# A change to a kernel

A Trainium2 kernel in raw Bass. Each change is traced through the code before it is run; then its result is given, and at the end why.

## The inputs

From the reference program:

~~~python
kernel_name = 'mk_early_fusion_d1_tok_img256_r4_6adcf0'
~~~

The reference program's inputs, by name, type and shape:

~~~text
x: float32 [128, 3, 128, 128]
txt: float32 [128, 32, 64]
L0_tok_ln_p1_g: float32 [3072]
L0_tok_ln_p1_b: float32 [3072]
L0_tok_W_patch: float32 [3072, 64]
L0_tok_b_patch: float32 [64]
L0_tok_ln_p2_g: float32 [64]
L0_tok_ln_p2_b: float32 [64]
L0_tok_cls: float32 [1, 1, 64]
L0_tok_pos: float32 [1, 17, 64]
L0_tok_attn_ln_g: float32 [4, 64]
L0_tok_attn_ln_b: float32 [4, 64]
L0_tok_Wqkv: float32 [4, 64, 768]
L0_tok_Wo: float32 [4, 256, 64]
L0_tok_bo: float32 [4, 64]
L0_tok_ff_ln_g: float32 [4, 64]
L0_tok_ff_ln_b: float32 [4, 64]
L0_tok_W1: float32 [4, 64, 128]
L0_tok_b1: float32 [4, 128]
L0_tok_W2: float32 [4, 128, 64]
L0_tok_b2: float32 [4, 64]
L0_tok_ln_f_g: float32 [64]
L0_tok_ln_f_b: float32 [64]
L0_ffn_W_gat: float32 [64, 16]
L0_ffn_att_src: float32 [4, 4]
L0_ffn_att_dst: float32 [4, 4]
L0_ffn_b_gat: float32 [16]
L0_ffn_ln_gamma: float32 [16]
L0_ffn_ln_beta: float32 [16]
L0_ffn_W1: float32 [4, 64, 128]
L0_ffn_b1: float32 [4, 128]
L0_ffn_W2: float32 [4, 128, 64]
L0_ffn_b2: float32 [4, 64]
L0_ffn_edge_index: int32 [2, 262144]
~~~

## The kernel

This version passes the check below. Parts that the changes do not touch are left out, as marked.

~~~python
from contextlib import ExitStack
import concourse.bass as bass
from concourse import mybir
F32 = mybir.dt.float32
I32 = mybir.dt.int32
U32 = mybir.dt.uint32
BF16 = mybir.dt.bfloat16
ALU = mybir.AluOpType
ACT = mybir.ActivationFunctionType
AX = mybir.AxisListType
B = 128
IMG = 128
PATCH = 32
GRID = IMG // PATCH
CH = 3
PD = CH * PATCH * PATCH
D = 64
NV = GRID * GRID + 1
NTXT = 32
NF = NV + NTXT
LAYERS = 4
HEADS = 4
DH = 64
MLP = 128
EXPERTS = 4
# ... lines 26 to 32 left out
    def __init__(self, eng, sem, per_round, round_no, before=0):
        self.eng, self.sem, self.per_round, self.round_no, self.n = eng, sem, per_round, round_no, 0
        self.before = before
    def step(self, ins):
        ins.then_inc(self.sem, 1)
        self.n += 1
    def settle(self):
        self.eng.wait_ge(self.sem, self.round_no * self.per_round + (self.before + self.n))
    def close(self):
        assert self.n == self.per_round, self.n
def wait_apart(eng, sem, value, passed):
    eng.wait_ge(sem, value)
    eng.sem_inc(passed, 1)
def spread(ap, at, count):
    shape = list(ap.shape)
    shape.insert(at, count)
    return ap.unsqueeze(at).to_broadcast(shape)
# ... lines 50 to 56 left out
    def sb(name, shape, dt=F32):
        return ctx.enter_context(nc.sbuf_tensor(name, shape, dt))
    def ps(name, shape, dt=F32):
        return ctx.enter_context(nc.psum_tensor(name, shape, dt))
    def sem(name):
        sems.append(nc.alloc_semaphore(name))
        return sems[-1]
    return sb, ps, sem
def block_masks(pool, done, images, tokens, left, right):
    n = 0
    for mask, scale in ((left, 1.0), (right, MASK)):
# ... lines 68 to 74 left out
        pool.affine_select(out=used, in_=used, compare_op=ALU.is_ge, fill=0.0, base=tokens,
                           pattern=pattern, channel_multiplier=-tokens).then_inc(done, 1)
        pool.wait_ge(done, n + 3)
        pool.affine_select(out=used, in_=used, compare_op=ALU.is_ge, fill=0.0, base=-1,
                           pattern=[[0, reps], [-1, images * tokens]], channel_multiplier=tokens).then_inc(done, 1)
# ... lines 80 to 104 left out
def embed_and_sort(nc, x, ln1_g, ln1_b, W, b_patch, ln2_g, ln2_b, cls, pos, tokens, edge_index, keys_sorted,
                   count_i, last_counts):
    GI = 16
# ... lines 108 to 112 left out
    PT = NG * GP // 128
# ... lines 114 to 119 left out
    with ExitStack() as ctx:
        sb, ps, sem = tools(nc, ctx)
# ... lines 122 to 139 left out
        half = sb("half_e", [128, PT])
# ... lines 141 to 183 left out
        stored = sem("e_stored")
# ... lines 185 to 201 left out
        def _(sync):
# ... lines 203 to 207 left out
            for n, row in enumerate((b_patch, ln2_g, ln2_b)):
                sync.dma_start(rows[:, n, :], row.partition_broadcast(128)).then_inc(params_in, 16)
            for b in range(128 // NP):
                sync.dma_start(posP[b * NP:(b + 1) * NP, :], pos[0, 1:NV, :]).then_inc(params_in, 16)
# ... lines 212 to 214 left out
            sync.dma_start(tok_view[:, 0, :], cls_all[:]).then_inc(stored, 16)
            sync.wait_ge(out_ready, 1)
            for t in range(PT):
                images = slice(t * (128 // NP), (t + 1) * (128 // NP))
                sync.dma_start(tok_view[images, 1:NV, :], y2[:, t, :]).then_inc(stored, 16)
            sync.wait_ge(stored, 16 * (1 + PT))
        @block.gpsimd
        def _(pool):
# ... lines 223 to 225 left out
            pool.memset(half[:], -0.5).then_inc(consts_set, 1)
# ... lines 227 to 234 left out
            with pool.Fori(0, 2) as n:
                pool.wait_ge(var_ready, n + 1)
                pool.tensor_tensor(stat[:, 2, :], stat[:, 1, :], half[:], ALU.pow).then_inc(rstd_ready, 1)
        @block.scalar
        def _(act):
            def load(g, s, nth):
                act.wait_ge(pix_used[s], 2 * nth)
                for c in range(CH):
                    for gy in range(GRID):
                        to = pix[s][c * PATCH:(c + 1) * PATCH, :].rearrange("i (b gy x) -> i b gy x", b=GI, gy=GRID)
# ... lines 245 to 247 left out
            for s in two:
                act.sem_inc(pix_used[s], 2)
            act.sem_inc(squares_used, 1)
            for s in two:
                load(s, s, 1)
            def pair(m, more):
                for s in two:
# ... lines 255 to 258 left out
                    act.sem_inc(pix_used[s], 1)
# ... lines 260 to 267 left out
        def _(pe):
# ... lines 269 to 277 left out
            for s in two:
                pe.sem_inc(acc_read[s], 1)
            with pe.Fori(0, NG // 2) as m:
                for s in two:
# ... lines 282 to 293 left out
                    pe.sem_inc(squares_used, 1)
# ... lines 295 to 309 left out
        def _(dve):
# ... lines 311 to 319 left out
            dve.reduce_sum(w_sum[:, 0, :], w_bias[:].rearrange("p n d -> p d n"), AX.X).then_inc(w_ready, 1)
            dve.reduce_sum(w_sum[:, 1, :], w_ext[:, :, 0:D].rearrange("p n d -> p d n"), AX.X).then_inc(w_ready, 1)
# ... lines 322 to 335 left out
            dve.reduce_sum(count[:, 0:1], work[:], AX.X).then_inc(counted, 1)
# ... lines 337 to 356 left out
            dve.tensor_tensor(const[:], aux[:, 0, :], rows[:, 0, :], ALU.add).then_inc(w_here, 1)
# ... lines 358 to 360 left out
            for s in two:
                dve.sem_inc(hot_used[s], 1)
            dve.sem_inc(sort_chain, 1)
            def sort_round(r):
                c = Chain(dve, sort_chain, 3, r, before=1)
                c.settle()
                dve.sem_inc(passed, 1)
# ... lines 368 to 398 left out
            dve.tensor_scalar(var, tot, 1.0 / D, EPS, ALU.mult, ALU.add).then_inc(var_ready, 1)
# ... lines 400 to 404 left out
            dve.tensor_tensor(y[:], y2[:], spread(rows[:, 2, :], 1, PT), ALU.add).then_inc(y_ready, 1)
            dve.wait_ge(y_ready, 1)
            dve.tensor_tensor(y2[:], y[:], spread(posP[:], 1, PT), ALU.add).then_inc(out_ready, 1)
# ... lines 408 to 414 left out
                                      ALU.is_equal).then_inc(hot_ready[q], 1)
            dve.wait_ge(hist_ready, 1)
# ... lines 417 to 432 stand in the diff
        sb, ps, sem = tools(nc, ctx)
        X = sb("X", [T, TILES, D])
        wqkv = sb("wqkv", [D, 3 * HD])
        wo = sb("wo", [128, HD // 128, D])
# ... lines 437 to 449 stand in the diff
        stat = [sb(f"stat_v{s}", [T, 3, NT]) for s in subs]
        hT = [sb(f"hT_v{s}", [D, C]) for s in subs]
        qz = [sb(f"qz_v{s}", [128, HEADS, C]) for s in subs]
        kT = [sb(f"kT_v{s}", [128, 2, C]) for s in subs]
        v = [sb(f"v_v{s}", [T, NT, HD]) for s in subs]
        P = [sb(f"P_v{s}", [T, NT * HEADS, T]) for s in subs]
        mx = [sb(f"mx_v{s}", [T, 2, NT * HEADS]) for s in subs]
        pT = [sb(f"pT_v{s}", [T, NT, HEADS * T]) for s in subs]
        oT = [sb(f"oT_v{s}", [128, 2, C]) for s in subs]
        act1 = [sb(f"act1_v{s}", [MLP, C]) for s in subs]
        xf = sb("xf", [T, TILES, D])
        yf = sb("yf", [T, TILES, D])
        fstat = sb("fstat", [T, 3, TILES])
        fhalf = sb("fhalf", [T, TILES])
        psum = ps("psum_v", [128, 8, 512])
        tokens_in = sem("v_tokens_in")
# ... lines 466 to 471 stand in the diff
        rstd_ready = [sem(f"v_rstd{s}") for s in subs]
        xh_ready = [sem(f"v_xh{s}") for s in subs]
# ... lines 474 to 493 left out
        dve_passed = sem("v_dve_passed")
# ... lines 495 to 497 left out
        stored = sem("v_stored")
        block = ctx.enter_context(nc.Block())
        def bank(s, n):
            return psum[:, SUBS * 2 * s + n, :]
        def banks(s, n):
            return psum[:, SUBS * 2 * s + n:SUBS * 2 * s + n + 2, :]
        def tiles(c, s):
# ... lines 505 to 516 stand in the diff
                sync.dma_start(wqkv[:], Wqkv[one].rearrange("l k n -> (l k) n")).then_inc(weights_in, 16)
                sync.dma_start(wo[:], Wo[one].rearrange("l (c k) n -> (l k) c n", k=128)).then_inc(weights_in, 16)
                sync.dma_start(w1[:], W1[one].rearrange("l k n -> (l k) n")).then_inc(weights_in, 16)
# ... lines 520 to 544 stand in the diff
                    pool.tensor_tensor(stat[s][:, 2, :], stat[s][:, 1, :], half[:], ALU.pow)\
# ... lines 546 to 552 stand in the diff
                act.wait_ge(weights_in, 16 * NW * (l + 1))
                with act.Fori(0, CHUNKS) as c:
                    r = l * CHUNKS + c
                    for s in subs:
                        act.wait_ge(t_ready[s], 2 * r + 1)
                        act.activation(hT[s][:], bank(s, 3)[0:D, 0:C], ACT.Identity,
                                       bias=gains[:, 1:2], scale=gains[:, 0:1]).then_inc(hT_ready[s], 1)
                    for s in subs:
                        act.wait_ge(qk_ready[s], r + 1)
                        q = bank(s, 0)[:, 0:2 * C].rearrange("p (h c) -> p h c", h=2)
                        act.activation(qz[s][0:DH, 0:HEADS:2, :], q[0:DH], ACT.Copy).then_inc(qk_out[s], 1)
                        act.activation(qz[s][DH:128, 1:HEADS:2, :], q[DH:128], ACT.Copy).then_inc(qk_out[s], 1)
# ... lines 565 to 569 left out
                    for s in subs:
                        act.wait_ge(pT_ready[s], r + 1)
                        act.activation(pT[s][:], banks(s, 2)[0:T, :, 0:HEADS * T], ACT.Copy).then_inc(pT_out[s], 1)
                    for s in subs:
                        act.wait_ge(o_ready[s], r + 1)
                        act.activation(oT[s][:], bank(s, 0)[:, 0:2 * C].rearrange("p (h c) -> p h c", h=2),
                                       ACT.Copy).then_inc(o_out[s], 1)
                    for s in subs:
                        act.wait_ge(t_ready[s], 2 * r + 2)
                        act.activation(hT[s][:], bank(s, 3)[0:D, 0:C], ACT.Identity,
                                       bias=gains[:, 3:4], scale=gains[:, 2:3]).then_inc(hT_ready[s], 1)
                    for s in subs:
                        act.wait_ge(h1_ready[s], r + 1)
                        act.activation(act1[s][:], bank(s, 2)[:, 0:C], ACT.Gelu, bias=b1c[:]).then_inc(gelu_ready[s], 1)
# ... lines 584 to 590 stand in the diff
                    r = l * CHUNKS + c
                    def transposed(s, nth):
                        wait_apart(pe, xh_ready[s], 2 * r + nth, pe_passed)
                        for t in range(NT):
                            last = pe.transpose(bank(s, 3)[0:D, t * T:(t + 1) * T], xh[s][:, t, :], ident[:])
# ... lines 596 to 598 left out
                    for s in subs:
                        pe.wait_ge(hT_ready[s], 2 * r + 1)
                        for m in range(4):
                            last = pe.matmul(bank(s, m // 2)[:, (m % 2) * C:(m % 2 + 1) * C],
                                             wqkv[:, m * 128:(m + 1) * 128], hT[s][:], start=True, stop=True)
                        last.then_inc(qk_ready[s], 1)
                        for t in range(NT):
                            last = pe.matmul(bank(s, 2)[0:T, t * HD:(t + 1) * HD], hT[s][:, t * T:(t + 1) * T],
                                             wqkv[:, 2 * HD:3 * HD], start=True, stop=True)
                        last.then_inc(v_ready[s], 1)
                    for s in subs:
# ... lines 610 to 617 stand in the diff
                                                 kT[s][:, h // 2, at], start=False, stop=(h == HEADS - 1),
                                                 skip_group_check=True)
                        last.then_inc(s_ready[s], 1)
                    for s in subs:
                        pe.wait_ge(p_ready[s], r + 1)
                        pe.wait_ge(v_out[s], r + 1)
                        for t in range(NT):
                            for h in range(HEADS):
                                last = pe.transpose(bank(s, 2 + t)[0:T, h * T:(h + 1) * T],
                                                    P[s][:, t * HEADS + h, :], ident[:])
                        last.then_inc(pT_ready[s], 1)
                    for s in subs:
                        pe.wait_ge(pT_out[s], r + 1)
                        for t in range(NT):
                            for h in range(HEADS):
                                to = bank(s, 0)[DH * (h % 2):DH * (h % 2) + DH,
                                                (h // 2) * C + t * T:(h // 2) * C + (t + 1) * T]
                                last = pe.matmul(to, v[s][:, t, h * DH:(h + 1) * DH],
                                                 pT[s][:, t, h * T:(h + 1) * T], start=True, stop=True)
                        last.then_inc(o_ready[s], 1)
                    for s in subs:
# ... lines 639 to 648 stand in the diff
                    for s in subs:
                        pe.wait_ge(hT_ready[s], 2 * r + 2)
                        pe.matmul(bank(s, 2)[:, 0:C], w1[:], hT[s][:], start=True, stop=True)\
                            .then_inc(h1_ready[s], 1)
                    for s in subs:
# ... lines 654 to 661 stand in the diff
            for s in subs:
# ... lines 663 to 671 stand in the diff
                    def normalise(nth):
                        total, var, rstd = (lambda s: stat[s][:, 0, :]), (lambda s: stat[s][:, 1, :]), \
                            (lambda s: stat[s][:, 2, :])
                        for s in subs:
                            if nth == 2:
                                ch[s].settle()
                                dve.sem_inc(dve_passed, 1)
                            ch[s].step(dve.reduce_sum(total(s), X[:, tiles(c, s), :], AX.X))
# ... lines 680 to 686 left out
                        for s in subs:
                            ch[s].settle()
                            ch[s].step(dve.reduce_sum(total(s), xh[s][:], AX.X))
                        for s in subs:
                            ch[s].settle()
                            dve.tensor_scalar(var(s), total(s), 1.0 / D, EPS, ALU.mult, ALU.add)\
                                .then_inc(var_ready[s], 1)
                        for s in subs:
# ... lines 695 to 700 stand in the diff
                        dve.tensor_copy(v[s][:].rearrange("p t n -> p (t n)"), bank(s, 2)[0:T, :])\
                            .then_inc(v_out[s], 1)
                    scores = [banks(s, 0)[0:T, :, 0:HEADS * T].rearrange("p t (h k) -> p t h k", h=HEADS)
                              for s in subs]
                    for s in subs:
                        dve.wait_ge(s_ready[s], r + 1)
                        ch[s].step(dve.reduce_max(mx[s][:, 0, :].rearrange("p (t h) -> p t h", t=NT),
                                                  scores[s], AX.X))
# ... lines 709 to 713 left out
                    for s in subs:
                        dve.wait_ge(exped[s], r + 1)
                        ch[s].step(dve.reduce_sum(mx[s][:, 0, :], P[s][:], AX.X))
                    for s in subs:
                        ch[s].settle()
                        ch[s].step(dve.reciprocal(mx[s][:, 1, :], mx[s][:, 0, :]))
                    for s in subs:
                        ch[s].settle()
# ... lines 722 to 733 stand in the diff
                            bank(s, 1)[0:T, NT * D:2 * NT * D].rearrange("p (t d) -> p t d", t=NT), ALU.add))
                    for s in subs:
                        ch[s].settle()
                    ch[0].close()
                    ch[1].close()
                dve.sem_inc(layer_done, 1)
# ... lines 740 to 749 left out
            dve.tensor_scalar(var, total, 1.0 / D, EPS, ALU.mult, ALU.add).then_inc(fvar, 1)
# ... lines 751 to 756 left out
            dve.tensor_tensor(xf[:], yf[:], spread(rows[:, 1, :], 1, TILES), ALU.add).then_inc(out_ready, 1)
def fuse_and_expert(nc, fused, gat_w, W1, b1, W2, b2, hidden, gat_h, expert_out):
    IPT = 2
    T = IPT * NF
    NT = 2
    C = NT * T
    TILES = B // IPT
    SUBS = 2
    ROUNDS = TILES // (NT * SUBS)
    EH = 2 * D
    STEPS = 14
    subs = range(SUBS)
    with ExitStack() as ctx:
        sb, ps, sem = tools(nc, ctx)
        H = sb("H", [T, TILES, D])
        wg = sb("wg", [D, GF])
# ... lines 773 to 780 stand in the diff
        half = sb("half_f", [T, NT])
        xr = [sb(f"xr_f{s}", [T, NT, D]) for s in subs]
        xc = [sb(f"xc_f{s}", [T, NT, D]) for s in subs]
# ... lines 784 to 786 left out
        hT = [sb(f"hT_f{s}", [D, C]) for s in subs]
        P = [sb(f"P_f{s}", [T, NT, T]) for s in subs]
        mx = [sb(f"mx_f{s}", [T, 2, NT]) for s in subs]
        pT = [sb(f"pT_f{s}", [T, C]) for s in subs]
        act1 = [sb(f"act1_f{s}", [EH, EXPERTS, C]) for s in subs]
        gh = [sb(f"gh_f{s}", [T, NT, GF]) for s in subs]
        eo = [sb(f"eo_f{s}", [T, NT, EXPERTS * D]) for s in subs]
# ... lines 794 to 800 stand in the diff
        xh_ready = [sem(f"f_xh{s}") for s in subs]
        t_ready = [sem(f"f_t{s}") for s in subs]
        hT_ready = [sem(f"f_hT{s}") for s in subs]
# ... lines 804 to 815 left out
        eo_out = [sem(f"f_eo_out{s}") for s in subs]
# ... lines 817 to 821 left out
        dve_passed = sem("f_dve_passed")
        block = ctx.enter_context(nc.Block())
        def bank(s, n):
            return psum[:, 4 * s + n, :]
        def tiles(r, s):
            return bass.ds((r * SUBS + s) * NT, NT)
        N_LOADS = 16 * (1 + 4 + EXPERTS)
        @block.sync
        def _(sync):
            sync.dma_start(H[:], fused.rearrange("(n p) d -> p n d", p=T)).then_inc(loaded, 16)
            sync.dma_start(wg[:], gat_w).then_inc(loaded, 16)
            sync.dma_start(w1[:], W1.rearrange("e k n -> k e n")).then_inc(loaded, 16)
# ... lines 834 to 841 stand in the diff
                for s in subs:
                    sync.wait_ge(gh_out[s], r + 1)
                    sync.dma_start(gat_view[:, tiles(r, s), :], gh[s][:]).then_inc(gh_stored[s], 16)
                    sync.wait_ge(eo_out[s], r + 1)
                    sync.dma_start(eo_view[:, tiles(r, s), :], eo[s][:]).then_inc(eo_stored[s], 16)
# ... lines 847 to 850 left out
                sync.wait_ge(gh_stored[s], 16 * (ROUNDS + 1))
                sync.wait_ge(eo_stored[s], 16 * (ROUNDS + 1))
        @block.gpsimd
# ... lines 854 to 871 stand in the diff
            with act.Fori(0, ROUNDS) as r:
                for s in subs:
                    act.wait_ge(t_ready[s], 2 * r + 1)
                    act.activation(hT[s][:], bank(s, 3)[0:D, 0:C], ACT.Copy).then_inc(hT_ready[s], 1)
# ... lines 876 to 878 left out
                for s in subs:
                    act.wait_ge(pT_ready[s], r + 1)
                    act.activation(pT[s][:], bank(s, 1)[0:T, 0:C], ACT.Copy).then_inc(pT_out[s], 1)
                for s in subs:
                    act.wait_ge(t_ready[s], 2 * r + 2)
                    act.activation(hT[s][:], bank(s, 3)[0:D, 0:C], ACT.Copy).then_inc(hT_ready[s], 1)
                for s in subs:
                    act.wait_ge(h1_ready[s], r + 1)
                    for e in range(EXPERTS):
                        last = act.activation(act1[s][:, e, :], bank(s, e // 2)[:, (e % 2) * C:(e % 2 + 1) * C],
                                              ACT.Gelu, bias=b1c[:, e:e + 1])
                    last.then_inc(gelu_ready[s], 1)
# ... lines 891 to 896 stand in the diff
                    wait_apart(pe, xh_ready[s], 2 * r + nth, pe_passed)
                    for t in range(NT):
                        last = pe.transpose(bank(s, 3)[0:D, t * T:(t + 1) * T], xh[s][:, t, :], ident[:])
                    last.then_inc(t_ready[s], 1)
                for s in subs:
# ... lines 902 to 908 stand in the diff
                        last = pe.matmul(bank(s, 0)[0:T, at], hT[s][:, at], hT[s][:, at],
                                         start=False, stop=(t == NT - 1), skip_group_check=True)
                    last.then_inc(s_ready[s], 1)
                for s in subs:
                    pe.wait_ge(p_ready[s], r + 1)
                    for t in range(NT):
                        last = pe.transpose(bank(s, 1)[0:T, t * T:(t + 1) * T], P[s][:, t, :], ident[:])
# ... lines 916 to 924 left out
                for s in subs:
                    pe.wait_ge(hT_ready[s], 2 * r + 2)
                    for e in range(EXPERTS):
                        last = pe.matmul(bank(s, e // 2)[:, (e % 2) * C:(e % 2 + 1) * C], w1[:, e, :], hT[s][:],
                                         start=True, stop=True)
                    last.then_inc(h1_ready[s], 1)
                    for t in range(NT):
                        last = pe.matmul(bank(s, 3)[0:T, C + t * GF:C + (t + 1) * GF],
                                         hT[s][:, t * T:(t + 1) * T], wg[:], start=True, stop=True)
                    last.then_inc(gat_ready[s], 1)
                for s in subs:
# ... lines 936 to 949 stand in the diff
                dve.sem_inc(eo_stored[s], 16)
            with dve.Fori(0, ROUNDS) as r:
                ch = [Chain(dve, chain[s], STEPS, r) for s in subs]
                def normalise(nth):
# ... lines 954 to 972 left out
                    for s in subs:
                        dve.wait_ge(rstd_ready[s], 2 * r + nth)
# ... lines 975 to 1004 left out
                for s in subs:
                    ch[s].step(dve.tensor_copy(H[:, tiles(r, s), :], xr[s][:]))
                for s in subs:
                    dve.wait_ge(gat_ready[s], r + 1)
                    dve.wait_ge(gh_stored[s], 16 * (r + 1))
                    dve.tensor_copy(gh[s][:], bank(s, 3)[0:T, C:C + NT * GF].rearrange("p (n d) -> p n d", n=NT))\
                        .then_inc(gh_out[s], 1)
# ... lines 1012 to 1019 stand in the diff
            dve.sem_inc(h_done, 1)
def route_edges(nc, keys_sorted, count_i, last_counts, gat_h, att_src, att_dst, src_table, agg):
    TF = GF + GH
    BT = 4
    SUBS = 2
    ROUNDS = COLS // (BT * SUBS)
    STRIDE = 7
    WIN = 3 * STRIDE
# ... lines 1028 to 1034 left out
    subs = range(SUBS)
    with ExitStack() as ctx:
        sb, ps, sem = tools(nc, ctx)
# ... lines 1038 to 1120 left out
        def turned_psum(s, wide):
            bank = (2 if wide else 5) * 512
# ... lines 1123 to 1132 left out
        def _(sync):
# ... lines 1134 to 1141 left out
            sync.dma_start(last_row[:], src_table[NODES - 1].partition_broadcast(128)).then_inc(last_in, 16)
        @block.gpsimd
        def _(pool):
# ... lines 1145 to 1156 left out
            for s in subs:
                pool.sem_inc(src_taken[s], 1)
            def gather(r):
                for s in subs:
                    pool.wait_ge(src_taken[s], r + 1)
                    pool.sem_inc(passed, 1)
                    pool.tensor_copy(node4[s][:], source[:, columns(r, s)]).then_inc(copied[s], 1)
                    pool.wait_ge(copied[s], r + 1)
                    pool.sem_inc(passed, 1)
# ... lines 1166 to 1172 left out
        def _(act):
# ... lines 1174 to 1177 left out
            for s in subs:
                act.sem_inc(batch_used[s], 1)
# ... lines 1180 to 1198 left out
        def _(pe):
            pe.wait_ge(decoded, 1)
            count = pe.value_load(count_i[0:1, 0:1], min_val=0, max_val=COLS)
            def path(wide):
# ... lines 1203 to 1242 left out
                first = None if wide else start_of(pe, 0)
# ... lines 1244 to 1253 left out
        def _(dve):
# ... lines 1255 to 1276 left out
            dve.reduce_max(ends[:, 0, 0, :], empty[:].rearrange(per_round, r=ROUNDS), AX.X).then_inc(ends_ready, 1)
# ... lines 1278 to 1280 left out
            dve.reduce_max(ends[:, 0, 1, :], empty[:].rearrange(per_round, r=ROUNDS), AX.X).then_inc(ends_ready, 1)
# ... lines 1282 to 1289 left out
            dve.reduce_sum(a_src, split(prod[:]), AX.X).then_inc(rows_ready, 1)
            dve.wait_ge(rows_ready, 1)
            dve.reduce_max(top[:, 0, :], a_src.rearrange("p t h -> p h t"), AX.X).then_inc(top_ready, 1)
# ... lines 1293 to 1322 left out
            dve.sem_inc(decoded, 1)
# ... lines 1324 to 1346 left out
            dve.tensor_tensor(dense[:, :, 0:GF], dense[:, :, 0:GF], prod[:], ALU.add).then_inc(dense_ready, 1)
            dve.tensor_tensor(dense[:, :, GF:TF], z[:, 0, :, :], z[:, 1, :, :], ALU.add).then_inc(dense_ready, 1)
            dve.wait_ge(dense_ready, 2)
            count = dve.value_load(count_i[0:1, 0:1], min_val=0, max_val=COLS)
            def path(wide):
# ... lines 1352 to 1355 left out
                def batches(r):
                    start = None if wide else start_of(dve, r)
                    c = [Chain(dve, chain[s], 6, r) for s in subs]
                    tokens = iota_f[:, 0:NF] if wide else iota_f[:, bass.ds(start * STRIDE, WIN)]
# ... lines 1360 to 1414 left out
                for s in subs:
                    one_hot(s, 0)
                    dve.sem_inc(batch_ready[s], 1)
                edge_rounds(dve, count, batches)
                dve.wait_ge(sums_ready, 1)
                if wide:
                    for n, at in enumerate((slice(0, HALF), slice(HALF, NF))):
                        size = (at.stop - at.start) * TF
                        dve.tensor_tensor(agg[:, at, :],
                                          psum[:, n * 512:n * 512 + size].rearrange("p (t f) -> p t f", f=TF),
                                          dense[:, at, :], ALU.add).then_inc(sums_read, 1)
                    dve.wait_ge(sums_read, 2)
                else:
                    dve.tensor_copy(agg[:], dense[:]).then_inc(sums_read, 1)
                    for n in range(STARTS):
                        at = slice(n * STRIDE, n * STRIDE + WIN)
                        dve.wait_ge(sums_read, n + 1)
                        dve.tensor_tensor(agg[:, at, :], agg[:, at, :],
                                          psum[:, n * 512:n * 512 + WIN * TF].rearrange("p (t f) -> p t f", f=TF),
                                          ALU.add).then_inc(sums_read, 1)
                    dve.wait_ge(sums_read, STARTS + 1)
            both_paths(dve, path)
def mix_experts(nc, agg, hidden, expert_out, b_gat, gamma, beta, out):
    TF = GF + GH
    with ExitStack() as ctx:
        sb, ps, sem = tools(nc, ctx)
        hid = sb("hid", [128, NF, D])
        eo = sb("eo_m", [128, NF, EXPERTS * D])
# ... lines 1443 to 1448 left out
        half = sb("half_m", [128, NF])
# ... lines 1450 to 1464 left out
        stored = sem("m_stored")
# ... lines 1466 to 1468 left out
        def _(sync):
            for n, row in enumerate((b_gat, gamma, beta)):
                sync.dma_start(rows[:, n, :], row.partition_broadcast(128)).then_inc(rows_in, 16)
            sync.dma_start(hid[:], by_node(hidden)).then_inc(hid_in, 16)
            sync.dma_start(eo[:], by_node(expert_out)).then_inc(eo_in, 16)
            sync.wait_ge(out_ready, 1)
            sync.dma_start(out, hid[:]).then_inc(stored, 16)
            sync.wait_ge(stored, 16)
        @block.gpsimd
        def _(pool):
            pool.memset(half[:], -0.5).then_inc(half_set, 1)
            pool.wait_ge(half_set, 1)
            pool.wait_ge(var_ready, 1)
            pool.tensor_tensor(stat[:, 2, :], stat[:, 1, :], half[:], ALU.pow).then_inc(rstd_ready, 1)
# ... lines 1483 to 1487 left out
        def _(dve):
# ... lines 1489 to 1503 left out
            dve.tensor_scalar(var, total, 1.0 / GF, EPS, ALU.mult, ALU.add).then_inc(var_ready, 1)
# ... lines 1505 to 1518 left out
            dve.tensor_tensor(gate[:], score[:], spread(mean, 2, EXPERTS), ALU.subtract).then_inc(shifted, 1)
# ... lines 1520 to 1528 left out
            for e in range(EXPERTS):
# ... lines 1530 to 1532 left out
                dve.tensor_tensor(hid[:], hid[:], part[e % 2][:], ALU.add).then_inc(out_parts, 1)
                dve.wait_ge(out_parts, 2 * e + 2)
            dve.sem_inc(out_ready, 1)
def early_fusion(nc, x, txt, ln1_g, ln1_b, W_patch, b_patch, ln2_g, ln2_b, cls, pos, attn_g, attn_b, Wqkv, Wo, bo,
# ... lines 1537 to 1540 left out
    tokens = scratch("tokens", (B * NV, D))
# ... lines 1542 to 1547 left out
        sb, _, _ = tools(nc, ctx)
# ... lines 1549 to 1583 left out
~~~

## The check

Each version is built for the chip and then run in the instruction-level simulator with its race detector on. The run must end, and the outputs must be finite and agree with the reference within bounds. A version can fail by a data race, a semaphore race, a deadlock, NaN or inf, wrong values, a read of memory that it has not written, or a refusal by the build. The simulator fills memory that was never written with NaN and refuses most reads of bytes that still belong to an earlier tile.

## Change 1, to the kernel above

~~~diff
--- before.py
+++ after.py
@@ -417,16 +417,18 @@
             dve.tensor_copy(last_counts[:], hist[:]).then_inc(count_ready, 1)
             dve.wait_ge(count_ready, 1)
 def run_vit(nc, tokens, ln_g, ln_b, Wqkv, Wo, bo, ff_g, ff_b, W1, b1, W2, b2, f_g, f_b, txt, fused):
-    IPT = 4
+    IPT = 7
     T = IPT * NV
     NT = 2
     C = NT * T
-    TILES = B // IPT
     SUBS = 2
-    CHUNKS = TILES // (NT * SUBS)
+    FULL = B // IPT
+    PART = B - FULL * IPT
+    CHUNKS = -(-B // (IPT * NT * SUBS))
+    TILES = CHUNKS * NT * SUBS
     HD = HEADS * DH
     NW = 11
-    STEPS = 13
+    STEPS = 15
     SCALE = DH ** -0.5
     subs = range(SUBS)
     with ExitStack() as ctx:
@@ -437,13 +439,14 @@
         w1 = sb("w1v", [D, MLP])
         w2 = sb("w2v", [MLP, D])
         b1c = sb("b1c", [MLP, 1])
-        bias = sb("bias_v", [128, 2, D])
-        first = sb("first_v", [128, T])
+        bias = sb("bias_v", [T, 2, D])
         gains = sb("gains_v", [D, 4])
         rows = sb("rows_v", [T, 2, D])
         ident = sb("ident_v", [T, T])
         maskL = sb("maskL_v", [128, 1, T])
         maskR = sb("maskR_v", [128, HEADS, T])
+        mask_left = sb("mask_left_v", [128, T], BF16)
+        mask_right = sb("mask_right_v", [128, HEADS * T], BF16)
         half = sb("half_v", [T, NT])
         xc = [sb(f"xc_v{s}", [T, NT, D]) for s in subs]
         xh = [sb(f"xh_v{s}", [T, NT, D]) for s in subs]
@@ -466,6 +469,8 @@
         weights_in = sem("v_weights_in")
         layer_done = sem("v_layer_done")
         consts = sem("v_consts")
+        masks_ready = sem("v_masks_ready")
+        padded = sem("v_padded")
         zeroed = sem("v_zeroed")
         chain = [sem(f"v_chain{s}") for s in subs]
         var_ready = [sem(f"v_var{s}") for s in subs]
@@ -505,12 +510,14 @@
             return bass.ds((c * SUBS + s) * NT, NT)
         @block.sync
         def _(sync):
-            sync.dma_start(X[:], tokens.rearrange("(n p) d -> p n d", p=T)).then_inc(tokens_in, 16)
+            sync.dma_start(X[:, 0:FULL, :], tokens[0:FULL * T].rearrange("(n p) d -> p n d", p=T))\
+                .then_inc(tokens_in, 16)
+            sync.wait_ge(padded, 1)
+            sync.dma_start(X[0:PART * NV, FULL, :], tokens[FULL * T:B * NV]).then_inc(tokens_in, 16)
             sync.dma_start(rows[:, 0, :], f_g.partition_broadcast(T)).then_inc(tokens_in, 16)
             sync.dma_start(rows[:, 1, :], f_b.partition_broadcast(T)).then_inc(tokens_in, 16)
             fused_view = fused.rearrange("(b t) d -> b t d", t=NF)
             sync.dma_start(fused_view[:, NV:NF, :], txt).then_inc(stored, 16)
-            sync.wait_ge(zeroed, 2)
             with sync.Fori(0, LAYERS) as l:
                 sync.wait_ge(layer_done, l + 1)
                 one = bass.ds(l, 1)
@@ -520,25 +527,26 @@
                 sync.dma_start(w2[:], W2[one].rearrange("l k n -> (l k) n")).then_inc(weights_in, 16)
                 sync.dma_start(b1c[:], b1[one].rearrange("l k -> k l")).then_inc(weights_in, 16)
                 for n, row in enumerate((bo, b2)):
-                    sync.dma_start(bias[0:1, n, :], row[one]).then_inc(weights_in, 16)
+                    sync.dma_start(bias[:, n, :], row[one].rearrange("l k -> (l k)").partition_broadcast(T))\
+                        .then_inc(weights_in, 16)
                 for n, col in enumerate((ln_g, ln_b, ff_g, ff_b)):
                     sync.dma_start(gains[:, n:n + 1], col[one].rearrange("l k -> k l")).then_inc(weights_in, 16)
             sync.wait_ge(out_ready, 1)
             for i in range(IPT):
-                sync.dma_start(fused_view[i:B:IPT, 0:NV, :].rearrange("n t d -> t n d"),
-                               xf[i * NV:(i + 1) * NV, :, :]).then_inc(stored, 16)
-            sync.wait_ge(stored, 16 * (IPT + 1))
+                sync.dma_start(fused_view[i:FULL * IPT:IPT, 0:NV, :].rearrange("n t d -> t n d"),
+                               xf[i * NV:(i + 1) * NV, 0:FULL, :]).then_inc(stored, 16)
+            for i in range(PART):
+                sync.dma_start(fused_view[FULL * IPT + i, 0:NV, :],
+                               xf[i * NV:(i + 1) * NV, FULL, :]).then_inc(stored, 16)
+            sync.wait_ge(stored, 16 * (1 + IPT + PART))
         @block.gpsimd
         def _(pool):
+            pool.memset(X[:, FULL:, :], 0.0).then_inc(padded, 1)
             n = block_masks(pool, consts, IPT, NV, maskL[:], maskR[:])
             n = identity(pool, consts, n, ident[:])
-            pool.memset(first[:], 0.0).then_inc(consts, 1)
-            pool.wait_ge(consts, n + 1)
-            pool.memset(first[0:1, :], 1.0).then_inc(consts, 1)
             pool.memset(half[:], -0.5).then_inc(consts, 1)
             pool.memset(fhalf[:], -0.5).then_inc(consts, 1)
-            pool.memset(bias[:], 0.0).then_inc(zeroed, 1)
-            pool.wait_ge(consts, n + 4)
+            pool.wait_ge(consts, n + 2)
             with pool.Fori(0, LAYERS * CHUNKS * 2) as r:
                 for s in subs:
                     pool.wait_ge(var_ready[s], r + 1)
@@ -546,7 +554,7 @@
                         .then_inc(rstd_ready[s], 1)
             pool.wait_ge(fvar, 1)
             pool.tensor_tensor(fstat[:, 2, :], fstat[:, 1, :], fhalf[:], ALU.pow).then_inc(frstd, 1)
-        N_CONSTS = 10 + 2 + 4
+        N_CONSTS = 10 + 2 + 2
         @block.scalar
         def _(act):
             with act.Fori(0, LAYERS) as l:
@@ -584,7 +592,8 @@
         @block.tensor
         def _(pe):
             pe.wait_ge(consts, N_CONSTS)
-            pe.wait_ge(zeroed, 2)
+            pe.wait_ge(zeroed, 1)
+            pe.wait_ge(masks_ready, 2)
             with pe.Fori(0, LAYERS) as l:
                 wait_apart(pe, weights_in, 16 * NW * (l + 1), pe_passed)
                 with pe.Fori(0, CHUNKS) as c:
@@ -610,8 +619,7 @@
                         pe.wait_ge(qk_out[s], 3 * (r + 1))
                         for t in range(NT):
                             at = slice(t * T, (t + 1) * T)
-                            pe.matmul(bank(s, t)[0:T, 0:HEADS * T], maskL[:, 0, :],
-                                      maskR[:].rearrange("p h t -> p (h t)"),
+                            pe.matmul(bank(s, t)[0:T, 0:HEADS * T], mask_left[:], mask_right[:],
                                       start=True, stop=False, skip_group_check=True)
                             for h in range(HEADS):
                                 last = pe.matmul(bank(s, t)[0:T, h * T:(h + 1) * T], qz[s][:, h, at],
@@ -639,10 +647,9 @@
                         pe.wait_ge(o_out[s], r + 1)
                         for t in range(NT):
                             to = bank(s, 1)[0:T, t * D:(t + 1) * D]
-                            pe.matmul(to, first[:], bias[:, 0, :], start=True, stop=False)
                             for m in range(2):
                                 last = pe.matmul(to, oT[s][:, m, t * T:(t + 1) * T], wo[:, m, :],
-                                                 start=False, stop=(m == 1))
+                                                 start=(m == 0), stop=(m == 1))
                         last.then_inc(wo_ready[s], 1)
                     for s in subs:
                         transposed(s, 2)
@@ -654,8 +661,7 @@
                         pe.wait_ge(gelu_ready[s], r + 1)
                         for t in range(NT):
                             to = bank(s, 1)[0:T, (NT + t) * D:(NT + t + 1) * D]
-                            pe.matmul(to, first[:], bias[:, 1, :], start=True, stop=False)
-                            last = pe.matmul(to, act1[s][:, t * T:(t + 1) * T], w2[:], start=False, stop=True)
+                            last = pe.matmul(to, act1[s][:, t * T:(t + 1) * T], w2[:], start=True, stop=True)
                         last.then_inc(w2_ready[s], 1)
         @block.vector
         def _(dve):
@@ -663,9 +669,13 @@
                 last = dve.memset(qz[s][:], 0.0)
             last.then_inc(zeroed, 1)
             dve.wait_ge(consts, N_CONSTS)
-            dve.wait_ge(tokens_in, 48)
+            dve.tensor_copy(mask_left[:], maskL[:, 0, :]).then_inc(masks_ready, 1)
+            dve.tensor_copy(mask_right[:], maskR[:].rearrange("p h t -> p (h t)")).then_inc(masks_ready, 1)
+            dve.wait_ge(tokens_in, 64)
             dve.sem_inc(layer_done, 1)
             with dve.Fori(0, LAYERS) as l:
+                dve.wait_ge(weights_in, 16 * NW * (l + 1))
+                dve.sem_inc(dve_passed, 1)
                 with dve.Fori(0, CHUNKS) as c:
                     r = l * CHUNKS + c
                     ch = [Chain(dve, chain[s], STEPS, r) for s in subs]
@@ -695,6 +705,9 @@
                             dve.wait_ge(rstd_ready[s], 2 * r + nth)
                             dve.tensor_tensor(xh[s][:], xc[s][:], spread(rstd(s), 2, D), ALU.mult)\
                                 .then_inc(xh_ready[s], 1)
+                        for s in subs:
+                            x = X[:, tiles(c, s), :]
+                            ch[s].step(dve.tensor_tensor(x, x, spread(bias[:, nth - 1, :], 1, NT), ALU.add))
                     normalise(1)
                     for s in subs:
                         dve.wait_ge(v_ready[s], r + 1)
@@ -722,12 +735,14 @@
                         dve.tensor_tensor(P[s][:], P[s][:], spread(mx[s][:, 1, :], 2, T), ALU.mult)\
                             .then_inc(p_ready[s], 1)
                     for s in subs:
+                        ch[s].settle()
                         dve.wait_ge(wo_ready[s], r + 1)
                         ch[s].step(dve.tensor_tensor(
                             X[:, tiles(c, s), :], X[:, tiles(c, s), :],
                             bank(s, 1)[0:T, 0:NT * D].rearrange("p (t d) -> p t d", t=NT), ALU.add))
                     normalise(2)
                     for s in subs:
+                        ch[s].settle()
                         dve.wait_ge(w2_ready[s], r + 1)
                         ch[s].step(dve.tensor_tensor(
                             X[:, tiles(c, s), :], X[:, tiles(c, s), :],
@@ -773,8 +788,9 @@
         w1 = sb("w1f", [D, EXPERTS, EH])
         w2 = sb("w2f", [EH, EXPERTS, D])
         b1c = sb("b1f", [EH, EXPERTS])
-        bias = sb("bias_f", [128, EXPERTS * D])
-        first = sb("first_f", [128, T])
+        bias = sb("bias_f", [T, EXPERTS * D])
+        mask_left = sb("mask_left_f", [128, T], BF16)
+        mask_right = sb("mask_right_f", [128, C], BF16)
         ident = sb("ident_f", [T, T])
         maskL = sb("maskL_f", [128, 1, T])
         maskR = sb("maskR_f", [128, NT, T])
@@ -794,7 +810,7 @@
         psum = ps("psum_f", [128, 8, 512])
         loaded = sem("f_loaded")
         consts = sem("f_consts")
-        zeroed = sem("f_zeroed")
+        masks_ready = sem("f_masks_ready")
         chain = [sem(f"f_chain{s}") for s in subs]
         var_ready = [sem(f"f_var{s}") for s in subs]
         rstd_ready = [sem(f"f_rstd{s}") for s in subs]
@@ -834,8 +850,7 @@
             sync.dma_start(w2[:], W2.rearrange("e k n -> k e n")).then_inc(loaded, 16)
             for e in range(EXPERTS):
                 sync.dma_start(b1c[:, e:e + 1], b1[e:e + 1, :].rearrange("e k -> k e")).then_inc(loaded, 16)
-            sync.wait_ge(zeroed, 1)
-            sync.dma_start(bias[0:1, :], b2.rearrange("(a e) d -> a (e d)", a=1)).then_inc(loaded, 16)
+            sync.dma_start(bias[:], b2.rearrange("e d -> (e d)").partition_broadcast(T)).then_inc(loaded, 16)
             gat_view = gat_h.rearrange("(n p) d -> p n d", p=T)
             eo_view = expert_out.rearrange("(n p) d -> p n d", p=T)
             with sync.Fori(0, ROUNDS) as r:
@@ -854,18 +869,14 @@
         def _(pool):
             n = block_masks(pool, consts, IPT, NF, maskL[:], maskR[:])
             n = identity(pool, consts, n, ident[:])
-            pool.memset(first[:], 0.0).then_inc(consts, 1)
+            pool.memset(half[:], -0.5).then_inc(consts, 1)
             pool.wait_ge(consts, n + 1)
-            pool.memset(first[0:1, :], 1.0).then_inc(consts, 1)
-            pool.memset(half[:], -0.5).then_inc(consts, 1)
-            pool.memset(bias[:], 0.0).then_inc(zeroed, 1)
-            pool.wait_ge(consts, n + 3)
             with pool.Fori(0, ROUNDS * 2) as r:
                 for s in subs:
                     pool.wait_ge(var_ready[s], r + 1)
                     pool.tensor_tensor(stat[s][:, 2, :], stat[s][:, 1, :], half[:], ALU.pow)\
                         .then_inc(rstd_ready[s], 1)
-        N_CONSTS = 10 + 2 + 3
+        N_CONSTS = 10 + 2 + 1
         @block.scalar
         def _(act):
             act.wait_ge(loaded, N_LOADS)
@@ -891,6 +902,7 @@
         @block.tensor
         def _(pe):
             pe.wait_ge(consts, N_CONSTS)
+            pe.wait_ge(masks_ready, 2)
             pe.wait_ge(loaded, N_LOADS)
             with pe.Fori(0, ROUNDS) as r:
                 def transposed(s, nth):
@@ -902,7 +914,7 @@
                     transposed(s, 1)
                 for s in subs:
                     pe.wait_ge(hT_ready[s], 2 * r + 1)
-                    pe.matmul(bank(s, 0)[0:T, 0:C], maskL[:, 0, :], maskR[:].rearrange("p n t -> p (n t)"),
+                    pe.matmul(bank(s, 0)[0:T, 0:C], mask_left[:], mask_right[:],
                               start=True, stop=False, skip_group_check=True)
                     for t in range(NT):
                         at = slice(t * T, (t + 1) * T)
@@ -936,14 +948,15 @@
                     pe.wait_ge(gelu_ready[s], r + 1)
                     for t in range(NT):
                         to = bank(s, 2)[0:T, t * EXPERTS * D:(t + 1) * EXPERTS * D]
-                        pe.matmul(to, first[:], bias[:], start=True, stop=False, skip_group_check=True)
                         for e in range(EXPERTS):
                             last = pe.matmul(to[:, e * D:(e + 1) * D], act1[s][:, e, t * T:(t + 1) * T],
-                                             w2[:, e, :], start=False, stop=(e == EXPERTS - 1),
-                                             skip_group_check=True)
+                                             w2[:, e, :], start=True, stop=True)
                     last.then_inc(eo_ready[s], 1)
         @block.vector
         def _(dve):
+            dve.wait_ge(consts, N_CONSTS)
+            dve.tensor_copy(mask_left[:], maskL[:, 0, :]).then_inc(masks_ready, 1)
+            dve.tensor_copy(mask_right[:], maskR[:].rearrange("p n t -> p (n t)")).then_inc(masks_ready, 1)
             dve.wait_ge(loaded, N_LOADS)
             for s in subs:
                 dve.sem_inc(gh_stored[s], 16)
@@ -1012,8 +1025,8 @@
                 for s in subs:
                     dve.wait_ge(eo_ready[s], r + 1)
                     dve.wait_ge(eo_stored[s], 16 * (r + 1))
-                    dve.tensor_copy(eo[s][:], bank(s, 2)[0:T, :].rearrange("p (n d) -> p n d", n=NT))\
-                        .then_inc(eo_out[s], 1)
+                    dve.tensor_tensor(eo[s][:], bank(s, 2)[0:T, :].rearrange("p (n d) -> p n d", n=NT),
+                                      spread(bias[:], 1, NT), ALU.add).then_inc(eo_out[s], 1)
                 for s in subs:
                     ch[s].settle()
                     ch[s].close()
~~~

### Trace

1. Hunks in order.
- Constants of `run_vit`: `IPT = 7`, so T=119, C=238, FULL=18, PART=2, CHUNKS=5, TILES=20; `STEPS = 15`.
- Buffers: `bias` becomes [T, 2, D], `first` goes, bf16 `mask_left` and `mask_right` arrive.
- Semaphores: `masks_ready` and `padded` are added.
- Sync: X arrives in two DMAs, the bias rows are broadcast, the stores are split.
- Pool: a memset of `X[:, FULL:, :]`; the `first` and `bias` memsets go; N_CONSTS is 14.
- PE: waits `zeroed` 1 and `masks_ready` 2; bf16 mask matmul into banks 0/1; bias matmuls removed in bank 1.
- DVE: mask copies, `tokens_in` 64, a `weights_in` wait, a bias step in `normalise`, two settles.
- `fuse_and_expert`: the same mask and bias changes, N_CONSTS 13, eo bank 2 without its seed, bias added during the evacuation.

2. Shapes at T=119. CHUNKS = ceil(128/28) = 5, and `tiles(c, s)` starts at (2c+s)*2: 0 and 2 first, 8 and 10 at c=2, 16 and 18 last. Tile 19 is the last index and X has 20. PSUM columns: q/k and o use 2C=476, scores and pT use HEADS*T=476, v uses 512, hT and h1 use 238, bank 1 uses 256. Each fits the 512 fp32 of a bank. Partitions reach 119. No overflow.

3. Who writes all of X before DVE reads it? Tiles 0..17 come from `tokens[0:FULL * T]`, 2142 rows. Pool writes tiles 18 and 19 and raises `padded`; sync waits for it and then loads 34 rows, 2142..2175, into tile 18. Four DMAs raise `tokens_in` (X, remainder, two rows), making 64, the value DVE awaits. The memset reaches DVE through padded, sync, the second DMA and `tokens_in`. The first DMA touches disjoint tiles, so it needs no order with the memset.

4. Can the zero padding give NaN? A zero row has var 0 plus EPS, as long as the arithmetic is the printed `1.0 / D, EPS, ALU.mult, ALU.add`; pow -0.5 is finite. Its scores and softmax are finite, and padded images are kept apart by the block mask. The padding is never stored.

5. Do the masks fit seven images? The selects keep x >= 17(p-1) and x < 17p, so partitions 1..7 each mark one image of 17 tokens, and those above 7 mark nothing. Initialisation lines 68 to 74 are left out; the former matmul already read all 128 partitions of both arrays. Casting `MASK` to bf16 leaves every in-image score with the same mask term, which the softmax cancels. Of partitions 1..7, at most one gives a nonzero term per element of the product.

6. Mask synchronisation. Block masks give 10 increments, identity 2, half and fhalf 2: 14, and pool waits n+2=14. DVE waits 14, copies both, each raising `masks_ready`; PE waits 2. Pool needs nothing from DVE before that, so no cycle. Both new matmul operands are bf16 in SBUF on 128 partitions, output fp32 PSUM.

7. Does the mixed-dtype group accumulate properly? The mask matmul has `start=True` over 476 columns of the bank, setting those bits in all four quadrants; four head matmuls with `start=False` add to them. t=0 and t=1 use banks 0 and 1. The Trainium skill's PSUM page says accumulation follows the written bits, in issue order of matmuls. That closes it.

8. An alignment question: `mask_left` is 119*2=238 bytes, which is 2 modulo 4, with fp32 `half` after the two masks. Whether the allocator pads a tensor's start is not printed. The skill requires element-aligned starts; this stays an unknown and is no finding.

9. Bias load. `row[one].rearrange("l k -> (l k)")` is 64 contiguous elements, broadcast to 119 partitions. Weight DMAs: 5+2+4=11=NW. DVE waits 176 at l=0, 352, 528, then 704. Can layer l+1's DMA overwrite bias during layer l? Sync waits `layer_done` l+1; the count is raised once before the loop and after each layer, following `ch[s].settle()`, which covers all chain steps including both bias reads. No race; each wait needs every DMA issued so far, so no partial set can meet it.

10. `zeroed`: with pool's bias memset gone only the DVE qz memset raises it, to 1. Sync's wait for 2 is removed and PE's becomes 1. No printed wait for 2 remains. Bias is now written in full by DMA, so its memset is not needed.

11. The new in-place step on X. In `normalise(1)` X is read by the first reduce and by the centring in left-out lines; later chain settles precede the xh reduce, and `rstd_ready` follows them. Bias is added last. The next write of those tiles follows the added `ch[s].settle()` before `wo_ready`. For nth=2 the wo addition is settled at the top of `normalise`, then the bias step, then the added settle before the w2 addition. Every read-after-write on X, which the skill's VectorE page says needs a semaphore, has one.

12. Would the bias leak into the normalised values? It is added after xh is formed; bo belongs to the attention residual and b2 to the MLP residual. `nth - 1` picks 0 then 1, matching `enumerate((bo, b2))`. The normalisation for the MLP sees X+bo+attention, as it should.

13. Chain counts: one extra step per `normalise`, two per chunk, 13 to 15. `close()` and the next round's base r*15 agree; the last base is 19*15=285, ending at 300.

14. PSUM bank 1 without bias matmuls. wo for t=0 starts at m=0 and ends at m=1 before t=1 starts, so clearing bits for t=1 harms no open group. The w2 outputs at columns 128..255 are single matmuls. w2 waits gelu, downstream of `normalise(2)`, whose settle completes DVE's read of columns 0..127. The next chunk's qk write into bank 1 needs an xh formed after the final settle. No collision.

15. Stores. `fused_view[i:126:7]` names 18 images against `xf[i*17:(i+1)*17, 0:18, :]`; images 126 and 127 come from tile 18. Rows n*119+17i map to image 7n+i. One text store, seven and two give 10, and sync waits 160. All destinations are disjoint.

16. `fuse_and_expert`. Constants 10+2+1=13; DVE copies masks after 13; PE waits 2. T=98, C=196, and `mask_right` [128, 196] matches the flattened maskR. Loads: H, wg, w1, w2, four b1c, one bias: 9, equal to `N_LOADS` 144. DVE waits it before any use of bias.

17. Expert outputs: each e writes 64 columns with `start=True, stop=True`; eight regions fill 512 columns and nothing accumulates, so clearing bits keeps earlier data. The evacuation has one PSUM input [98,2,256] and one SBUF input broadcast to the same shape, legal for VectorE. It waits `eo_ready` and `eo_stored`, as the former copy did.

18. Weighing: no failing access was found. The riskiest new access is the in-place bias update of X; the settle before each residual addition closes it. Residual doubt rests on tensor start padding after 238 bytes and on left-out lines. The forecast is a pass.

Verdict before the run: it passes the check (chance of passing: 84 in 100).

### Result

The version passed the check.

## Why change 1 passed

A near version failed with a data race:

~~~text
RaceCondition: Single-core race (core 0)
READ(X) without proper synchronization with prior op WRITE(X) which is DVE instruction #734, but this READ is only synchronized with DVE instructions through #733.
Prior Instruction I-1241 : DVE TensorTensor out=[dt.float32@X_set:R[DVE_tmp_1114][[1280, 119], [1, 128]]] in=[dt.float32@X_set:R[DVE_tmp_1114][[1280, 119], [1, 128]], dt.float32@bias_v_set+64:[[128, 119], [0, 2], [1, 64]]] op=AluOpType.add  update:S[v_chain0]++1
[cut]
~~~

From that version to this one (the hunks that bear on the fault; 9 others are left out):

~~~diff
--- before.py
+++ after.py
@@ -736,4 +736,5 @@
                             .then_inc(p_ready[s], 1)
                     for s in subs:
+                        ch[s].settle()
                         dve.wait_ge(wo_ready[s], r + 1)
                         ch[s].step(dve.tensor_tensor(
@@ -742,4 +743,5 @@
                     normalise(2)
                     for s in subs:
+                        ch[s].settle()
                         dve.wait_ge(w2_ready[s], r + 1)
                         ch[s].step(dve.tensor_tensor(
~~~

The riskiest access is the new in-place `dve.tensor_tensor(x, x, spread(bias[:, nth - 1, :], 1, NT), ALU.add)`. It writes X as the last chain step of `normalise`, and the next residual addition reads the same tiles. In the passing version, `ch[s].settle()` before that addition waits for the bias step.

The near version lacks both settles. Its message names an unsynchronised READ(X) after DVE #734, an add reading `bias_v_set+64`. Offset 64 is the second bias row, so this is the step from `normalise(2)`; `v_chain0` means s=0. The reader is not named; likely it is the `w2_ready` addition. That wait does not cover the bias step, because PE's work starts from `xh_ready`, raised before it.

After `normalise(1)`, the softmax settles already cover the bo step, since `settle` waits for every chain step so far. The settle before `wo_ready` is therefore not what orders that bias write. Adding only the settle before `w2_ready` was not run.

The deciding rule is in the message and on the Trainium skill's VectorE page: same-engine issue order does not make a read-after-write safe; the race detector asks for synchronization with the write.

On a chip. No chip run of this version is shown, and a pass in the simulator leaves that open.

The trace in hindsight. Step 11 decided it: "the bias step, then the added settle before the w2 addition" is the order the near version lacked. One detail of step 2 was false: partitions reach 128, not 119, because the q/k matmul writes `bank(s, m // 2)[:, ...]` from 128 weight columns; that still fits, so the forecast did not depend on it. The recounts hold: 14 constants, `tokens_in` 64, 11 weight DMAs, 15 chain steps with a last base of 285, 160 for the stores, and 144 loads.

Steps 5 and 11 rested partly on left-out lines (mask initialisation and `MASK`, the centring), as did step 4's finiteness. The pass settles step 8's doubt about tensor starts after the 238-byte mask only so far as build and simulator go.

To carry over. When a bias add is moved to an in-place VectorE write, check that a wait or an explicit drain that covers that write stands before the next VectorE read of that tensor; a wait on a TensorE result launched before the write does not cover it.
